# A change to a kernel

A Trainium2 kernel in raw Bass for eight cores. Each change is traced through the code before it is run; then its result is given, and at the end why.

## The inputs

From the reference program:

~~~python
kernel_name = 'mk_prb_d2_jaxref_1024_1e7640'
~~~

The reference program's inputs, by name, type and shape, before any split over the cores:

~~~text
L0_attn_x: float32 [8, 2048, 1024]
L0_attn_W_in: float32 [2048, 1024]
L0_attn_W_state: float32 [128, 1024]
L0_attn_W_dt: float32 [128, 1024]
L0_attn_b_dt: float32 [128]
L0_attn_A_log: float32 [128]
L0_attn_W_C: float32 [1024, 128]
L0_attn_D: float32 [1024]
L0_attn_W_out: float32 [1024, 1024]
L0_ffn_gate_w: float32 [8, 1024]
L0_ffn_w_gate: float32 [4096, 1024]
L0_ffn_w_up: float32 [4096, 1024]
L0_ffn_w_down: float32 [1024, 4096]
L0_ffn_A1: float32 [8, 16, 1024]
L0_ffn_B1: float32 [8, 4096, 16]
L0_ffn_A3: float32 [8, 16, 1024]
L0_ffn_B3: float32 [8, 4096, 16]
L0_ffn_A2: float32 [8, 16, 4096]
L0_ffn_B2: float32 [8, 1024, 16]
L1_attn_log_lambda: float32 [1024]
L1_attn_b_w: float32 [1024, 1024]
L1_attn_b_b: float32 [1024]
L1_attn_c_w: float32 [1024, 1024]
L1_attn_c_b: float32 [1024]
L1_ffn_gate_w: float32 [16, 1024]
L1_ffn_w1: float32 [16, 1024, 512]
L1_ffn_w2: float32 [16, 512, 1024]
L1_ffn_w3: float32 [16, 1024, 512]
L1_ffn_ws1: float32 [1024, 1024]
L1_ffn_ws2: float32 [1024, 1024]
L1_ffn_ws3: float32 [1024, 1024]
~~~

## The kernel

This version passes the check below. Parts that the changes do not touch are left out, as marked.

~~~python
import numpy as np
from contextlib import ExitStack
import concourse.bass as bass
import concourse.mybir as mybir
# ... lines 5 to 10 stand in the diff
AX = mybir.AxisListType
T = 2048
D = 1024
NT = T // 128
NTB = 4
NDC = 8
NFC = 32
E0, E1, R = 8, 16, 16
# ... lines 19 to 24 stand in the diff
    def __init__(self, handle, at):
        self.handle, self.at, self.total = handle, at, 0
    def inc(self, key, by=1):
        self.total += by
        self.at[key] = self.total
        return self.handle, by
    def val(self, key):
        return self.handle, self.at.get(key, 1)
# ... lines 33 to 35 left out
def _prep_weights(ins):
# ... lines 37 to 51 left out
    for k, nm in enumerate(("L0_ffn_w_gate", "L0_ffn_w_up")):
        wg = ins[nm].reshape(32, 128, 8, 128)
        st[:, :, k * 1024:(k + 1) * 1024] = wg.transpose(0, 3, 2, 1).reshape(32, 128, 1024)
    for k, nm in enumerate(("L0_ffn_B1", "L0_ffn_B3")):
# ... lines 56 to 77 left out
    v[:, 26] = 1e-5
# ... lines 79 to 89 stand in the diff
    return {k: np.ascontiguousarray(a, dtype=f) for k, a in w.items()}
_W_SHAPES = {
    "wun": [128, 8192], "wga": [128, 8192], "wsd": [128, 2048], "wc": [128, 1024],
    "wot": [128, 8192], "a13": [128, 2048], "gw0": [128, 64], "gw1": [128, 128],
# ... lines 94 to 100 stand in the diff
    values = {}
    _program(values)
    return _program(values)
def _program(values):
    nc = bass.Bass("TRN2", target_bir_lowering=False)
    x = nc.dram_tensor("x", [T, D], F32, kind="ExternalInput").ap()
    W = {nm: nc.dram_tensor(nm, sh, F32, kind="ExternalInput").ap()
         for nm, sh in _W_SHAPES.items()}
    out = nc.dram_tensor("out", [T, D], F32, kind="ExternalOutput").ap()
# ... lines 110 to 116 stand in the diff
    m_sp = nc.dram_tensor("m_sp", [128, 2048], BF16, kind="Internal").ap()
    w0_sp = nc.dram_tensor("w0_sp", [128, 1024], F32, kind="Internal").ap()
    with ExitStack() as ctx:
        def sem(nm):
            return Count(ctx.enter_context(nc.semaphore(nm)), values.setdefault(nm, {}))
        top = 16512
        O_XNT = top
        O_WD = O_XNT + 32 * KB
        O_R = O_WD + 64 * KB
        O_STR = O_R + 64 * KB
# ... lines 127 to 129 left out
        O_RING = O_W0 + 4 * KB
        O_B2 = O_RING + 7 * KB
        O_XST1 = O_B2 + 2 * KB
        O_XNB1 = O_XST1 + 4 * KB
        O_SMALL = O_XNB1 + 2 * KB
        def at(nm, off, shape, dt=BF16):
            return nc.alloc_sbuf_tensor_at(nm, shape, dt, offset=off)
# ... lines 137 to 181 left out
        MM = [MALL[:, 1024 * k:1024 * k + 1024] for k in range(2)]
# ... lines 183 to 188 left out
        XST = [at("XST0", O_RING, [128, D], F32), at("XST1", O_XST1, [128, D], F32)]
        XNB = [at("XNB0", O_RING + 4 * KB, [128, D]), at("XNB1", O_XNB1, [128, D])]
# ... lines 191 to 208 stand in the diff
        PR = at("PR1", OG + 3 * KB, [128, 4, NT, 16], F32)
        PROD = at("PROD1", OG + 7 * KB, [128, 4, NT, 16], F32)
# ... lines 211 to 213 left out
        OG2 = OG + 11 * KB + 512
# ... lines 215 to 220 left out
        RK = at("RK1", OG2 + 1152, [128, 4, NT], F32)
        STK = at("STK1", OG2 + 1408, [128, 4, NT], F32)
# ... lines 223 to 248 stand in the diff
        VC = {"bdt": 0, "alog": 1, "dcol": 2, "ll": 10, "bb": 18, "eps": 26, "negrate": 27,
              "lam": 28, "oml": 36, "omlbb": 44, "t0": 52, "t1": 53, "rank16": 56, "rank8": 64,
              "rank4": 68}
        def vc(nm, w=1, j=0):
# ... lines 253 to 255 left out
        con_v = sem("constants_by_vector")
# ... lines 257 to 263 stand in the diff
        rs_ready = sem("rstd_step")
# ... lines 265 to 303 left out
        ac_ready = sem("act_ready")
        zm_v = sem("z_mixed")
        xp_in = [sem(f"x1p_tile_in{i}") for i in range(2)]
        dn_full = sem("down_in_psum")
# ... lines 308 to 312 left out
        xt1_full = sem("xn1_transposed_in_psum")
# ... lines 314 to 321 stand in the diff
        h_ready = sem("h_scanned")
        log1_full = sem("logits1_in_psum")
        log1_kept = sem("logits1_kept")
        g1_v = sem("gating1_step_by_vector")
# ... lines 326 to 333 stand in the diff
        ss_ready = sem("shared_silu_ready")
        sa_ready = sem("shared_act_ready")
        ew_in = [sem(f"expert_weights_in{i}") for i in range(NS)]
        xr_in = [sem(f"block_rows_in{i}") for i in range(2)]
        rt_full = sem("block_rows_transposed_in_psum")
        rt_ready = sem("block_rows_transposed")
        e1_full = sem("expert_h1_in_psum")
        e3_full = sem("expert_h3_in_psum")
        es_ready = sem("expert_silu_ready")
        ea_ready = sem("expert_rows_act_ready")
        at_full = sem("expert_act_transposed_in_psum")
# ... lines 345 to 353 stand in the diff
        def U(h, fc, tb2):
            return (h * NFC + fc) * 2 + tb2
        NU = 2 * NFC
        def sync_program(sync):
            sync.dma_start(out=vcon[:, :], in_=W["vcon"]).then_inc(*con_in.inc("vcon", 16))
            sync.dma_start(out=ident[:, :], in_=W["ident"]).then_inc(*con_in.inc("ident", 16))
# ... lines 360 to 368 left out
            for i in range(NT):
# ... lines 370 to 372 left out
                if i + 4 < NT:
                    sync.wait_ge(*xp_out[i % 4].val(i))
                    sync.dma_start(out=XS[i % 4][:, :], in_=x[(i + 4) * 128:(i + 5) * 128, :]
# ... lines 376 to 388 stand in the diff
                    sync.dma_start(out=XST[t % 2][:, :], in_=x1p[i * 128:(i + 1) * 128, :]
                                   ).then_inc(*xp_in[t % 2].inc(i, 16))
                if h == 1:
                    sync.wait_ge(*x1_out[1].val(7))
                    sync.wait_ge(*xn1_ready.val(7))
                    sync.wait_ge(*xn_out[1].val(7))
                load_x1p(1)
                sync.wait_ge(*ac_ready.val(U(h, NFC - 1, 1)))
                sync.wait_ge(*zz_full.val((U(h, NFC - 1, 1), 1)))
                sync.wait_ge(*zm_v.val((h, 1, 5)))
                load_x1p(0)
                if h == 0:
# ... lines 401 to 408 stand in the diff
                    sync.dma_start(out=x1d[i * 128:(i + 1) * 128, :], in_=XST[t % 2][:, :]
                                   ).then_inc(*x1_out[t % 2].inc(i, 16))
                    sync.wait_ge(*xn1_ready.val(i))
                    sync.dma_start(out=xnd[i * 128:(i + 1) * 128, :], in_=XNB[t % 2][:, :]
                                   ).then_inc(*xn_out[t % 2].inc(i, 16))
                    if t + 2 < 8:
                        sync.wait_ge(*x1_out[t % 2].val(i))
                        load_x1p(t + 2)
                if h == 0:
# ... lines 418 to 457 stand in the diff
                               ).then_inc(*p_out[i % 2].inc(i, 16))
                sync.wait_ge(*p_out[i % 2].val(i))
# ... lines 460 to 470 stand in the diff
                               in_=W["wd"][:, fc * 1024:(fc + 2) * 1024]).then_inc(*wd_in.inc(0, 16))
        def cast_expert(pool, n):
            e, (nm, off) = n // 3, (("w1", 0), ("w3", 4096), ("w2", 8192))[n % 3]
            pool.dma_start(out=wcat[e * 128:(e + 1) * 128, off:off + 4096], in_=W[nm][e]
                           ).then_inc(*wcat_out.inc(0, 16))
        def load_expert(pool, s, j):
            b = s * SL + j
            pool.indirect_dma_start(out=EW[s][:, :], out_offset=None, in_=wcat,
# ... lines 479 to 488 stand in the diff
# ... lines 489 to 491 left out
            pool.dma_start(out=WC[:, :], in_=W["wc"]).then_inc(*w_in["wc"].inc(0, 16))
# ... lines 493 to 511 left out
            for h in range(2):
                for fc in range(NFC):
                    n = h * NFC + fc
                    if n >= 3:
                        p = n - 3
                        pool.wait_ge(*zz_full.val((U(p // NFC, p % NFC, 1), 1)))
# ... lines 518 to 521 left out
                        if h == 0 and fc == 7:
                            for i in range(4):
# ... lines 524 to 572 stand in the diff
# ... lines 573 to 659 left out
            for n, (ec, tb) in enumerate(XB_ORDER):
                act.wait_ge(*xb_full.val(n))
# ... lines 662 to 666 left out
# ... lines 667 to 692 stand in the diff
                    act.activation(ES[p % 2][:, :], PS[1 + p % 2][:, :], AF.Silu).then_inc(*es_ready.inc(p))
# ... lines 694 to 705 stand in the diff
            if n >= 3:
                act.wait_ge(*a_ready.val(n - 3))
            if n == 4 * NFC:
                act.wait_ge(*x1_out[0].val(6))
                act.wait_ge(*xn_out[0].val(6))
            act.activation(SR[n % 3][:, :], PS[i % 2][:, :], AF.Silu).then_inc(*s_ready.inc(n))
        def ln1_scalar(act, i):
# ... lines 713 to 720 left out
# ... lines 721 to 728 stand in the diff
        def tensor_program(pe):
# ... lines 730 to 741 left out
            def fold():
                pe.wait_ge(*w_in["wsd"].val(0))
                pe.wait_ge(*w_in["wun"].val(0))
                for k in range(4):
                    for q in range(2):
                        dc = 2 * k + q
# ... lines 748 to 999 left out
        def layer1(pe):
# ... lines 1001 to 1009 left out
# ... lines 1010 to 1029 stand in the diff
                    m = pe.matmul(PS[ic % 2][:, :], lhsT=WS1[:, dc, ic * 128:(ic + 1) * 128],
                                  rhs=XNT[:, dc, tb * 512:(tb + 1) * 512], start=dc == 0, stop=dc == 7)
                m.then_inc(*s1_full.inc((tb, ic)))
# ... lines 1033 to 1039 stand in the diff
            def rows_transposed(p):
                pe.wait_ge(*xr_in[p % 2].val(p))
# ... lines 1042 to 1048 stand in the diff
                m.then_inc(*rt_full.inc(p))
            def first(p, lo, bank, full):
                w = EW[p % NS]
                for dc in range(8):
                    m = pe.matmul(PS[bank][:, :], lhsT=XRT[p % 2][:, dc, :],
# ... lines 1054 to 1062 stand in the diff
                        pe.wait_ge(*es_ready.val(p - 2))
                    first(p, 0, 1 + p % 2, e1_full)
                if p > 0:
                    pe.wait_ge(*ea_ready.val(p - 1))
                    if p >= 2:
                        pe.wait_ge(*at_ready.val(p - 2))
                    for ic in range(4):
# ... lines 1070 to 1103 stand in the diff
            vec.wait_ge(*con_in.val("ident"))
# ... lines 1105 to 1108 left out
            vec.tensor_tensor(vc("t1"), vc("t1"), vc("t0"), OP.add).then_inc(*con_v.inc("softplus"))
# ... lines 1110 to 1303 left out
        def down_vector(vec, h):
# ... lines 1305 to 1321 left out
            for t in range(8):
# ... lines 1323 to 1325 left out
                for dh in range(2):
                    n = 2 * i + dh
                    cols = slice(dh * 512, dh * 512 + 512)
# ... lines 1329 to 1349 left out
        def layer1_vector(vec):
            vec.wait_ge(*log1_full.val(15))
            vec.tensor_copy(SC[:, 0:8, :], LG1[:, :, :]).then_inc(*log1_kept.inc("h0"))
# ... lines 1353 to 1386 stand in the diff
                                   OP.mult, OP.add).then_inc(*h_ready.inc(ec))
        def top4(vec):
            def step(nm, instr):
                instr.then_inc(*g1_v.inc(nm))
                vec.wait_ge(*g1_v.val(nm))
# ... lines 1392 to 1423 left out
                step(("X", k), vec.scalar_tensor_tensor(CU[:, :, :], PR[:, k, :, :], -4.0, CU[:, :, :],
                                                        OP.mult, OP.add))
            step("sel", vec.tensor_scalar(SELB[:, :, :], CU[:, :, :], 0.0, None, OP.is_lt))
        def places(vec):
            def step(nm, instr):
                instr.then_inc(*g1_v.inc(nm))
# ... lines 1430 to 1436 stand in the diff
                                           first_rows.unsqueeze(1).broadcast_to([128, 16, 16]), OP.is_gt))
            step("blocks", vec.tensor_reduce(NBK[:, :], NBT[:, :, :], AX.X, OP.add))
            step("ends", vec.tensor_tensor_scan(END[:, :], one.broadcast_to([128, 16]), NBK[:, :], 0.0,
                                                OP.mult, OP.add))
            step("starts", vec.tensor_tensor(STA[:, :], END[:, :], NBK[:, :], OP.subtract))
            ranks = PS[5][:, 0:256].rearrange("p (t e) -> p t e", t=NT, e=16)
            step("rk0", vec.tensor_tensor(PROD[:, :, :, :], PR[:, :, :, :], of_slot(ranks), OP.mult))
            step("rk1", vec.tensor_reduce(RK[:, :, :], PROD[:, :, :, :], AX.X, OP.add))
            step("st0", vec.tensor_tensor(PROD[:, :, :, :], PR[:, :, :, :],
                                          STA[:, :].unsqueeze(1).unsqueeze(1).broadcast_to([128, 4, NT, 16]),
# ... lines 1447 to 1452 stand in the diff
            same = NEQ[:, :, :].rearrange("p s j -> p (s j)")
            step("eb0", vec.tensor_tensor(EBT[:, :, :], END[:, :].unsqueeze(1).broadcast_to([128, NB, 16]),
                                          block.unsqueeze(2).broadcast_to([128, NB, 16]), OP.is_le))
            step("eb", vec.tensor_reduce(flat, EBT[:, :, :], AX.X, OP.add))
            step("first", vec.memset(NEQ[:, :, 0:1], 0.0))
            step("same", vec.tensor_tensor(NEQ[:, :, 1:SL], EB[:, :, 1:SL], EB[:, :, 0:SL - 1], OP.is_equal))
            step("row", vec.tensor_scalar(flat, flat, 128.0, part, OP.mult, OP.add))
            step("wix", vec.scalar_tensor_tensor(WIX[:, :], same, float(NOT_IN), flat, OP.mult, OP.add))
        def shared_vector(vec, tb):
            if tb == 0:
                vec.wait_ge(*xb_full.val(31))
                vec.wait_ge(*h_ready.val(7))
            for ic in range(8):
# ... lines 1466 to 1472 stand in the diff
            x_ = XT[i % 2]
            for dh in range(2):
# ... lines 1475 to 1489 stand in the diff
            block.sync(sync_program)
            block.scalar(scalar_program)
# ... lines 1492 to 1507 left out
~~~

## The check

Each version is built for the chip and then run in the instruction-level simulator with its race detector on. The run must end, and the outputs must be finite and agree with the reference within bounds. A version can fail by a data race, a semaphore race, a deadlock, NaN or inf, wrong values, a read of memory that it has not written, or a refusal by the build. The simulator fills memory that was never written with NaN and refuses most reads of bytes that still belong to an earlier tile.

## Change 1, to the kernel above

~~~diff
--- before.py
+++ after.py
@@ -5,6 +5,7 @@
 from concourse.bass_utils import run_bass_kernel_spmd
 F32 = mybir.dt.float32
 BF16 = mybir.dt.bfloat16
+F16 = mybir.dt.float16
 U32 = mybir.dt.uint32
 AF = mybir.ActivationFunctionType
 OP = mybir.AluOpType
@@ -19,6 +20,7 @@
 KB = 1024
 NS, SL = 4, 20
 NB = NS * SL
+NP = NB - 1
 NOT_IN = 8192
 DT_TOP = float(np.log(np.expm1(10.0)))
 class Count:
@@ -79,11 +81,12 @@
     v[:, 56:72] = np.arange(16, 0, -1)
     w["vcon"] = v
     w["ident"] = np.eye(128, dtype=f)
-    g = np.zeros((128, 128), f)
+    g = np.zeros((128, 192), f)
     g[:, 0:16] = 128 * np.arange(16)
-    g[:, 16:96] = np.arange(80)
-    g[:, 96] = np.arange(128)
-    g[:, 97] = 1
+    g[:, 16] = np.arange(128)
+    g[:, 17] = 1
+    g[:, 32:48] = 128 * np.arange(16)[None, :] + np.arange(128)[:, None]
+    g[:, 64:192] = np.arange(128)
     w["gcon"] = g
     w["tri"] = np.triu(np.ones((128, 128), f), 1)
     w["ones"] = np.ones((128, 128), f)
@@ -94,7 +97,7 @@
     "st": [32, 128, 2432], "wd": [128, 32768], "b2": [128, 1024],
     "bw": [128, 8192], "cw": [128, 8192], "ws1": [128, 8192], "ws3": [128, 8192],
     "ws2": [128, 8192], "w1": [16, 128, 4096], "w3": [16, 128, 4096],
-    "w2": [16, 128, 4096], "cb": [1, 1024], "gcon": [128, 128], "tri": [128, 128],
+    "w2": [16, 128, 4096], "cb": [1, 1024], "gcon": [128, 192], "tri": [128, 128],
     "ones": [128, 128], "vcon": [128, 80], "ident": [128, 128],
 }
 def build():
@@ -110,7 +113,6 @@
     x1p = nc.dram_tensor("x1p", [T, D], F32, kind="Internal").ap()
     x1d = nc.dram_tensor("x1d", [T, D], F32, kind="Internal").ap()
     xnd = nc.dram_tensor("xnd", [T, D], BF16, kind="Internal").ap()
-    xsd = nc.dram_tensor("xsd", [NB * 128, D], BF16, kind="Internal").ap()
     ysd = nc.dram_tensor("ysd", [NB * 128, D], F32, kind="Internal").ap()
     wcat = nc.dram_tensor("wcat", [E1 * 128, 12288], BF16, kind="Internal").ap()
     xa_sp = nc.dram_tensor("xa_sp", [128, 4096], BF16, kind="Internal").ap()
@@ -191,18 +193,14 @@
         BW = at("BW", O_STR, [128, 8, 1024])
         V = [at(f"V{i}", O_R + 8 * KB * i, [128, T], F32) for i in range(4)]
         H1 = at("H1", O_R + 32 * KB, [128, 8, T])
-        WS1 = at("WS1", O_WD, [128, 8, 1024])
-        WS3 = at("WS3", O_WD + 16 * KB, [128, 8, 1024])
-        XN1 = at("XN1", O_WD + 32 * KB, [128, NT, D])
-        SHA = [at(f"SHA{i}", (O_STR + 8 * KB * i) if i < 2 else (O_R + 8 * KB * i), [128, 8, 512])
-               for i in range(4)]
-        SS = [at(f"SS{i}", O_RING + KB * i, [128, 512]) for i in range(3)]
+        WS1 = at("WS1", O_STR + 22 * KB, [128, 8, 1024])
+        WS3 = at("WS3", O_WD + 48 * KB, [128, 8, 1024])
+        SHA = [at(f"SHA{i}", o, [128, 8, 512]) for i, o in enumerate(
+            (O_STR, O_XNT + 48 * KB, O_XNT + 72 * KB, O_XNT + 96 * KB))]
         LG1 = at("LG1", O_SMALL + 1472, [128, 8, 16], F32)
-        ZERO = at("ZERO", O_XNB1, [128, D])
-        GC = at("GC", O_RING + 6 * KB, [128, 128], F32)
-        TRI = at("TRI", O_RING + 6 * KB + 512, [128, 128])
-        ONE = at("ONE", O_RING + 6 * KB + 768, [128, 128])
-        OG = O_STR + 16 * KB
+        R1 = at("R1", O_WD, [128, 4, NT, 128], F16)
+        B1 = at("B1", O_WD + 16 * KB, [128, 4, NT, NB], F16)
+        OG = O_WD + 26 * KB
         SC = at("SC1", OG, [128, NT, 16], F32)
         CU = at("CU1", OG + KB, [128, NT, 16], F32)
         E1Q = at("EQ1", OG + 2 * KB, [128, NT, 16], F32)
@@ -223,26 +221,36 @@
         NBK = at("NBK1", OG2 + 1664, [128, 16], F32)
         END = at("END1", OG2 + 1728, [128, 16], F32)
         STA = at("STA1", OG2 + 1792, [128, 16], F32)
+        QQ = at("QQ1", OG2 + 1856, [128, 4, NT], F32)
+        RR = at("RR1", OG2 + 2112, [128, 4, NT], F32)
+        BL = at("BL1", OG2 + 2368, [128, 4, NT], F32)
         EB = at("EB1", OG2, [128, NS, SL], F32)
         NEQ = at("NEQ1", OG2 + 320, [128, NS, SL], F32)
+        OC = O_WD + 41 * KB
+        GC = at("GC", OC, [128, 192], F32)
+        TRI = at("TRI", OC + KB, [128, 128])
+        ONE = at("ONE", OC + KB + 256, [128, 128])
+        SS = [at(f"SS{i}", OC + (2 + i) * KB, [128, 512]) for i in range(3)]
         CK = at("CK1", O_SMALL + 1472, [128, 4, NT], F32)
         POS = at("POS1", O_SMALL + 1728, [128, 4, NT], U32)
         WIX = at("WIX1", O_SMALL + 2272, [128, NB], U32)
-        OS = (O_WD + 32 * KB, O_WD + 56 * KB, O_XNT + 40 * KB, O_XNT)
-        EW = [at(f"EW{i}", o, [128, 12288]) for i, o in enumerate(OS)]
-        OB = O_STR + 16 * KB
+        IDX = at("IDX1", O_XNB1 + 1280, [128, NB], U32)
+        EW = [at(f"EW{i}", O_WD + 24 * KB * i, [128, 12288]) for i in range(NS)]
+        OB = O_STR + 8 * KB
         XR = [at(f"XR{i}", OB + 2 * KB * i, [128, D]) for i in range(2)]
         XRT = [at(f"XRT{i}", OB + (4 + 2 * i) * KB, [128, 8, 128]) for i in range(2)]
         ES = [at(f"ES{i}", OB + (8 + i) * KB, [128, 512]) for i in range(2)]
         EA = [at(f"EA{i}", OB + (10 + i) * KB, [128, 512]) for i in range(2)]
         EAT = [at(f"EAT{i}", OB + (12 + i) * KB, [128, 4, 128]) for i in range(2)]
-        YB = [at(f"YB{i}", OB + (14 + 4 * i) * KB, [128, D], F32) for i in range(2)]
-        CB = at("CB", OB + 22 * KB, [128, D], F32)
-        CW = at("CW", O_XNT + 24 * KB, [128, 8, 1024])
-        WS2 = at("WS2", O_WD + 32 * KB, [128, 8, 1024])
-        XT = [at(f"XT{i}", O_WD + (48 + 4 * i) * KB, [128, D], F32) for i in range(2)]
-        YG = [at(f"YG{i}", (O_WD + (56 + 4 * i) * KB) if i < 6 else (O_XNT + (40 + 4 * (i - 6)) * KB),
-                 [128, D], F32) for i in range(12)]
+        YB = [at(f"YB{i}", O_STR + (38 + 2 * i) * KB, [128, 512], F32) for i in range(3)]
+        WS3B = at("WS3B", O_WD, [128, 8, 1024])
+        CW = at("CW", O_WD + 24 * KB, [128, 8, 1024])
+        WS2 = at("WS2", O_WD + 48 * KB, [128, 8, 1024])
+        NYG = 7
+        YG = [at(f"YG{i}", (O_WD + (72 + 4 * i) * KB) if i < 6 else OB, [128, D], F32) for i in range(NYG)]
+        XT = [at(f"XT{i}", OB + (4 + 4 * i) * KB, [128, D], F32) for i in range(2)]
+        CB = at("CB", O_STR + 38 * KB, [128, D], F32)
+        S2R = [at(f"SP{i}", O_STR + (42 + i) * KB, [128, 512]) for i in range(3)]
         PS = [ctx.enter_context(nc.psum_tensor(f"PS{i}", [128, 512], F32)) for i in range(8)]
         def pb(i):
             return PS[i][:, :].bitcast(BF16)
@@ -257,7 +265,7 @@
         idb_ready = sem("identity_cast")
         w_in = {nm: sem("in_" + nm) for nm in
                 ("gw0", "gw1", "wun", "wsd", "wga", "wc", "wot", "a13", "b2", "bw", "cw",
-                 "ws1", "ws3", "ws2", "tri", "ones")}
+                 "ws1", "ws3", "ws3b", "ws2", "tri", "ones")}
         wd_in = sem("in_wd")
         xs_in = [sem(f"x_tile_in{i}") for i in range(8)]
         x_stats = sem("x_stats")
@@ -314,8 +322,6 @@
         xnt1_ready = sem("xnt1_ready")
         x1_out = [sem(f"x1_stored{i}") for i in range(2)]
         xn_out = [sem(f"xn1_stored{i}") for i in range(2)]
-        zero_ready = sem("zeros_ready")
-        zeros_out = sem("rows_zeroed")
         wcat_out = sem("expert_weights_cast")
         xb_full = sem("xb_in_psum")
         v_ready = sem("v_ready")
@@ -326,8 +332,8 @@
         g1_s = sem("gating1_step_by_scalar")
         gcon_in = sem("routing_constants_in")
         rank_full = sem("ranks_in_psum")
-        xn1_in = sem("xn1_rows_in")
-        rows_out = sem("rows_scattered")
+        b1_ready = sem("blocks_one_hot")
+        inv_full = sem("tokens_of_rows_in_psum")
         cb_in = sem("c_b_in")
         s1_full = sem("shared_h1_in_psum")
         s3_full = sem("shared_h3_in_psum")
@@ -345,9 +351,9 @@
         at_ready = sem("expert_act_transposed")
         ey_full = sem("expert_out_in_psum")
         ey_ready = sem("expert_out_kept")
-        y_out = [sem(f"expert_out_stored{i}") for i in range(2)]
+        y_out = [sem(f"expert_out_stored{i}") for i in range(3)]
         xt_in = [sem(f"x1_tile_in{i}") for i in range(2)]
-        yg_in = [sem(f"expert_rows_in{i}") for i in range(12)]
+        yg_in = [sem(f"expert_rows_in{i}") for i in range(NYG)]
         p_full = sem("layer1_out_in_psum")
         p_v = sem("layer1_out_step")
         p_out = [sem(f"out_stored{i}") for i in range(2)]
@@ -376,13 +382,6 @@
                                    ).then_inc(*xs_in[i % 4].inc(("again", i + 4), 16))
             for i in range(4):
                 sync.wait_ge(*xp_out[i].val(12 + i))
-            sync.wait_ge(*zero_ready.val(0))
-            flat = xsd.rearrange("(p r) d -> p (r d)", p=128)
-            for c in range(10):
-                sync.dma_start(out=flat[:, c * 8192:(c + 1) * 8192].rearrange("p (r d) -> p r d", r=8, d=D),
-                               in_=ZERO[:, :].unsqueeze(1).broadcast_to([128, 8, D])
-                               ).then_inc(*zeros_out.inc(0, 16))
-            sync.wait_ge(*zeros_out.val(0))
             for h in range(2):
                 def load_x1p(t):
                     i = 8 * h + t
@@ -401,8 +400,6 @@
                     sync.wait_ge(*spill.val(("xa",)))
                     sync.dma_start(out=XAALL[:, :], in_=xa_sp).then_inc(*xa_in.inc(0, 16))
                     sync.dma_start(out=W0B[:, :], in_=w0_sp).then_inc(*w0_in.inc(0, 16))
-                else:
-                    sync.dma_start(out=GC[:, :], in_=W["gcon"]).then_inc(*gcon_in.inc(0, 16))
                 for t in range(8):
                     i = 8 * h + t
                     sync.wait_ge(*x1_ready.val(2 * i + 1))
@@ -418,40 +415,25 @@
                     sync.wait_ge(*dn_full.val(15))
                     sync.dma_start(out=MALL[:, :], in_=m_sp).then_inc(*m_in.inc(0, 16))
             sync.wait_ge(*dn_full.val(31))
-            sync.wait_ge(*xn_out[0].val(14))
-            sync.wait_ge(*xn_out[1].val(15))
-            for i in range(NT):
-                sync.dma_start(out=XN1[:, i, :], in_=xnd[i * 128:(i + 1) * 128, :]
-                               ).then_inc(*xn1_in.inc(0, 16))
-            sync.wait_ge(*rows_out.val(0))
-            sync.wait_ge(*g1_v.val("c"))
-            sync.wait_ge(*g1_v.val("wix"))
-            sync.wait_ge(*x1_out[0].val(14))
-            sync.wait_ge(*x1_out[1].val(15))
-            sync.wait_ge(*sa_ready.val(31))
-            sync.dma_start(out=CB[:, :], in_=W["cb"].broadcast_to([128, D])).then_inc(*cb_in.inc(0, 16))
-            def load_rows(p):
+            sync.dma_start(out=GC[:, :], in_=W["gcon"]).then_inc(*gcon_in.inc(0, 16))
+            for i in range(2):
+                sync.wait_ge(*x1_out[i].val(14 + i))
+                sync.wait_ge(*xn_out[i].val(14 + i))
+            for p in range(NP):
                 b = (p % NS) * SL + p // NS
-                sync.dma_start(out=XR[p % 2][:, :], in_=xsd[b * 128:(b + 1) * 128, :]
-                               ).then_inc(*xr_in[p % 2].inc(p, 16))
-            def store_rows(p):
-                b = (p % NS) * SL + p // NS
-                sync.wait_ge(*ey_ready.val((p, 1)))
-                sync.dma_start(out=ysd[b * 128:(b + 1) * 128, :], in_=YB[p % 2][:, :]
-                               ).then_inc(*y_out[p % 2].inc(p, 16))
-            load_rows(0)
-            load_rows(1)
-            for p in range(NB):
-                if p + 2 < NB:
-                    sync.wait_ge(*rt_full.val(p))
-                    load_rows(p + 2)
-                if p > 0:
-                    store_rows(p - 1)
-            store_rows(NB - 1)
-            sync.wait_ge(*ey_full.val((NB - 4, 1)))
+                for dh in range(2):
+                    n = 2 * p + dh
+                    sync.wait_ge(*ey_ready.val(n))
+                    sync.dma_start(out=ysd[b * 128:(b + 1) * 128, dh * 512:(dh + 1) * 512], in_=YB[n % 3][:, :]
+                                   ).then_inc(*y_out[n % 3].inc(n, 16))
+            sync.wait_ge(*ea_ready.val(NP - 1))
+            sync.wait_ge(*at_ready.val(NP - 1))
             for i in range(2):
                 sync.dma_start(out=XT[i][:, :], in_=x1d[i * 128:(i + 1) * 128, :]
                                ).then_inc(*xt_in[i].inc(i, 16))
+            for n in range(2 * NP - 3, 2 * NP):
+                sync.wait_ge(*y_out[n % 3].val(n))
+            sync.dma_start(out=CB[:, :], in_=W["cb"].broadcast_to([128, D])).then_inc(*cb_in.inc(0, 16))
             for i in range(NT):
                 sync.wait_ge(*p_v.val((i, "y3")))
                 sync.dma_start(out=out[i * 128:(i + 1) * 128, :], in_=XT[i % 2][:, :]
@@ -460,11 +442,11 @@
                 if i + 2 < NT:
                     sync.dma_start(out=XT[i % 2][:, :], in_=x1d[(i + 2) * 128:(i + 3) * 128, :]
                                    ).then_inc(*xt_in[i % 2].inc(i + 2, 16))
-        def load_w(pool, nm, dst, n, by):
+        def load_w(pool, nm, dst, n, by, signal=None):
             flat = dst[:, :, :].rearrange("p a b -> p (a b)")
             for c in range(0, n, by):
                 pool.dma_start(out=flat[:, c:c + by], in_=W[nm][:, c:c + by]
-                               ).then_inc(*w_in[nm].inc(0, 16))
+                               ).then_inc(*w_in[signal or nm].inc(0, 16))
         def load_wd(pool, lo, hi):
             for fc in range(lo, hi, 2):
                 pool.dma_start(out=WD[:, fc:fc + 2, :].rearrange("p a b -> p (a b)"),
@@ -479,10 +461,10 @@
                                     in_offset=bass.IndirectOffsetOnAxis(ap=WIX[:, b:b + 1], axis=0),
                                     bounds_check=last_row[0], oob_is_err=False
                                     ).then_inc(*ew_in[s].inc(j, 16))
+        CAST_AT = list(range(14, NFC, 3)) + list(range(NFC + 4, 2 * NFC, 3))
         last_row = []
         def gpsimd_program(pool):
             last_row.append(pool.to_reg(E1 * 128 - 1))
-            pool.memset(ZERO[:, :], 0.0).then_inc(*zero_ready.inc(0))
             pool.wait_ge(*xs_in[3].val(3))
             load_w(pool, "wsd", WSD, 2048, 2048)
             load_w(pool, "wun", WUN, 8192, 2048)
@@ -524,49 +506,75 @@
                                 pool.wait_ge(*xp_out[i].val(12 + i))
                         if h == 0 and 7 <= fc < 11:
                             load_wd(pool, 24 + 2 * (fc - 7), 26 + 2 * (fc - 7))
-                        if 12 <= n < 60:
-                            cast_expert(pool, n - 12)
+                        if n in CAST_AT:
+                            cast_expert(pool, CAST_AT.index(n))
+                        if n == NFC + 2:
+                            for t in range(8):
+                                pool.wait_ge(*dn_full.val(2 * t + 1))
+                                cast_expert(pool, len(CAST_AT) + 2 * t)
+                                cast_expert(pool, len(CAST_AT) + 2 * t + 1)
             pool.wait_ge(*zz_full.val((U(1, NFC - 1, 1), 1)))
             load_w(pool, "bw", BW, 8192, 2048)
-            pool.wait_ge(*ac_ready.val(U(1, NFC - 1, 1)))
+            done = len(CAST_AT) + 16
+            for n in range(done, 48):
+                pool.wait_ge(*dn_full.val(17 + 2 * ((n - done) // 2)))
+                cast_expert(pool, n)
+            pool.wait_ge(*dn_full.val(31))
             pool.dma_start(out=TRI[:, :], in_=W["tri"]).then_inc(*w_in["tri"].inc(0, 16))
             pool.dma_start(out=ONE[:, :], in_=W["ones"]).then_inc(*w_in["ones"].inc(0, 16))
-            pool.wait_ge(*dn_full.val(31))
+            pool.wait_ge(*x1_out[0].val(14))
+            pool.wait_ge(*xn_out[0].val(14))
             load_w(pool, "ws1", WS1, 8192, 2048)
             load_w(pool, "ws3", WS3, 8192, 2048)
-            pool.wait_ge(*xn1_in.val(0))
-            pool.wait_ge(*zeros_out.val(0))
-            pool.wait_ge(*g1_v.val("pos"))
-            for k in range(4):
-                for i in range(NT):
-                    pool.indirect_dma_start(out=xsd, out_offset=bass.IndirectOffsetOnAxis(
-                        ap=POS[:, k, i:i + 1], axis=0), in_=XN1[:, i, :], in_offset=None
-                    ).then_inc(*rows_out.inc(0, 16))
+            pool.wait_ge(*g1_v.val("b1"))
+            pool.tensor_tensor(B1[:, :, :, :], B1[:, :, :, :],
+                               GC[:, 32:48].unsqueeze(1).unsqueeze(3).broadcast_to([128, 4, NT, NB]), OP.mult
+                               ).then_inc(*b1_ready.inc(0))
+            def load_rows(p):
+                b = (p % NS) * SL + p // NS
+                pool.indirect_dma_start(out=XR[p % 2][:, :], out_offset=None, in_=xnd,
+                                        in_offset=bass.IndirectOffsetOnAxis(ap=IDX[:, b:b + 1], axis=0)
+                                        ).then_inc(*xr_in[p % 2].inc(p, 16))
             pool.wait_ge(*g1_v.val("wix"))
             pool.wait_ge(*wcat_out.val(0))
-            pool.wait_ge(*rows_out.val(0))
+            pool.wait_ge(*inv_full.val(0))
+            pool.wait_ge(*g1_v.val("idx"))
+            pool.wait_ge(*xb_full.val(31))
+            for i in range(2):
+                pool.wait_ge(*xn_out[i].val(14 + i))
+                load_rows(i)
             load_expert(pool, 0, 0)
+            pool.wait_ge(*sa_ready.val(7))
+            pool.wait_ge(*ss_ready.val(7))
+            load_expert(pool, 1, 0)
             pool.wait_ge(*h_ready.val(7))
-            load_expert(pool, 1, 0)
-            pool.wait_ge(*s3_full.val((3, 7)))
+            pool.wait_ge(*s3_full.val((0, 7)))
             load_expert(pool, 2, 0)
             load_expert(pool, 3, 0)
-            load_w(pool, "cw", CW, 8192, 2048)
-            for p in range(NS, NB):
-                pool.wait_ge(*ey_full.val((p - NS, 1)))
-                load_expert(pool, p % NS, p // NS)
-            pool.wait_ge(*ey_full.val((NB - 4, 1)))
-            load_w(pool, "ws2", WS2, 8192, 2048)
-            for i in range(2):
-                pool.wait_ge(*y_out[i].val(NB - 2 + i))
+            for p in range(NP):
+                if p + 2 < NP:
+                    pool.wait_ge(*rt_full.val(p))
+                    load_rows(p + 2)
+                if 1 <= p and p + 3 < NP:
+                    pool.wait_ge(*ey_full.val(2 * (p - 1) + 1))
+                    load_expert(pool, (p + 3) % NS, (p + 3) // NS)
+            for s, nm, dst in ((3, "", None), (0, "ws3", WS3B), (1, "cw", CW), (2, "ws2", WS2)):
+                if dst is not None:
+                    last = max(p for p in range(NP) if p % NS == s)
+                    pool.wait_ge(*ey_full.val(2 * last + 1))
+                    load_w(pool, nm, dst, 8192, 2048, "ws3b" if nm == "ws3" else nm)
+            for n in range(2 * NP - 3, 2 * NP):
+                pool.wait_ge(*y_out[n % 3].val(n))
+            pool.wait_ge(*ey_full.val(2 * NP - 1))
+            pool.wait_ge(*rt_full.val(NP - 1))
             for i in range(NT):
                 for k in range(4):
                     n = 4 * i + k
-                    if n >= 12:
-                        pool.wait_ge(*p_v.val(((n - 12) // 4, f"y{(n - 12) % 4}")))
-                    pool.indirect_dma_start(out=YG[n % 12][:, :], out_offset=None, in_=ysd,
+                    if n >= NYG:
+                        pool.wait_ge(*p_v.val(((n - NYG) // 4, f"y{(n - NYG) % 4}")))
+                    pool.indirect_dma_start(out=YG[n % NYG][:, :], out_offset=None, in_=ysd,
                                             in_offset=bass.IndirectOffsetOnAxis(ap=POS[:, k, i:i + 1], axis=0)
-                                            ).then_inc(*yg_in[n % 12].inc(n, 16))
+                                            ).then_inc(*yg_in[n % NYG].inc(n, 16))
         def scalar_program(act):
             act.wait_ge(*con_in.val("ident"))
             act.activation(vc("t0"), vc("alog"), AF.Abs).then_inc(*con_s.inc("abs"))
@@ -667,26 +675,33 @@
                 if n == 3:
                     act.wait_ge(*g1_v.val("shift"))
                     act.activation(SC[:, :, :], SC[:, :, :], AF.Exp).then_inc(*g1_s.inc("exp"))
-            for n in range(32):
-                act.wait_ge(*s1_full.val((n // 8, n % 8)))
-                if n >= 3:
-                    act.wait_ge(*sa_ready.val(n - 3))
-                elif n == 0:
-                    act.wait_ge(*x1_out[0].val(14))
-                    act.wait_ge(*xn_out[0].val(14))
-                act.activation(SS[n % 3][:, :], PS[n % 2][:, :], AF.Silu).then_inc(*ss_ready.inc(n))
-            act.wait_ge(*rows_out.val(0))
-            act.wait_ge(*g1_v.val("c"))
-            act.wait_ge(*g1_v.val("wix"))
+            def shared_silu(tb):
+                ring = SS if tb == 0 else S2R
+                for ic in range(8):
+                    n = 8 * tb + ic
+                    act.wait_ge(*s1_full.val((tb, ic)))
+                    if n >= 3:
+                        act.wait_ge(*sa_ready.val(n - 3))
+                    elif n == 0:
+                        act.wait_ge(*dn_full.val(31))
+                    if n == 8:
+                        act.wait_ge(*y_out[(2 * NP - 1) % 3].val(2 * NP - 1))
+                        act.wait_ge(*y_out[(2 * NP - 2) % 3].val(2 * NP - 2))
+                        act.wait_ge(*xr_in[(NP - 1) % 2].val(NP - 1))
+                        act.wait_ge(*xr_in[(NP - 2) % 2].val(NP - 2))
+                    act.activation(ring[n % 3][:, :], PS[n % 2][:, :], AF.Silu).then_inc(*ss_ready.inc(n))
+            shared_silu(0)
             def rows_transposed(p):
                 act.wait_ge(*rt_full.val(p))
                 if p >= 2:
                     act.wait_ge(*e3_full.val(p - 2))
+                else:
+                    act.wait_ge(*xb_full.val(31))
                 act.copy(XRT[p % 2][:, :, :], pb(0).rearrange("p (c t) -> p c t", c=8, t=128)
                          ).then_inc(*rt_ready.inc(p))
             rows_transposed(0)
-            for p in range(NB + 1):
-                if p < NB:
+            for p in range(NP + 1):
+                if p < NP:
                     act.wait_ge(*e1_full.val(p))
                     if p >= 2:
                         act.wait_ge(*ea_ready.val(p - 2))
@@ -694,12 +709,14 @@
                 if p > 0:
                     act.wait_ge(*at_full.val(p - 1))
                     if p >= 3:
-                        act.wait_ge(*ey_full.val((p - 3, 1)))
+                        act.wait_ge(*ey_full.val(2 * (p - 3) + 1))
                     act.copy(EAT[(p - 1) % 2][:, :, :],
                              pb(5)[:, 0:512].rearrange("p (c t) -> p c t", c=4, t=128)
                              ).then_inc(*at_ready.inc(p - 1))
-                if p + 1 < NB:
+                if p + 1 < NP:
                     rows_transposed(p + 1)
+            for tb in range(1, NTB):
+                shared_silu(tb)
         def silu_unit(act, i, k):
             n = 2 * i + k
             act.wait_ge(*(d1_full if k else c1_full).val(i))
@@ -721,8 +738,6 @@
             if i % 8 >= 2:
                 act.wait_ge(*xt1_full.val(i - 2))
                 act.wait_ge(*xn_out[p].val(i - 2))
-            elif i == 1:
-                act.wait_ge(*zeros_out.val(0))
             act.activation(XNB[p][:, :], XST[p][:, :], AF.Identity, bias=NM1[:, p:p + 1],
                            scale=RS1[:, p:p + 1]).then_inc(*xn1_ready.inc(i))
         XB_ORDER = [(0, 0), (0, 1), (0, 2), (0, 3)] + [(ec, tb) for ec in range(1, 8) for tb in range(4)]
@@ -1010,20 +1025,36 @@
             ranks(pe)
             for n in range(16, 32):
                 xb(pe, n)
+            pe.wait_ge(*g1_v.val("r1"))
+            pe.wait_ge(*b1_ready.val(0))
+            for k in range(4):
+                for i in range(NT):
+                    m = pe.matmul(PS[7][:, 0:NB], lhsT=R1[:, k, i, :], rhs=B1[:, k, i, :],
+                                  start=k + i == 0, stop=k == 3 and i == NT - 1)
+            m.then_inc(*inv_full.inc(0))
             pe.wait_ge(*w_in["ws1"].val(0))
             pe.wait_ge(*w_in["ws3"].val(0))
             for n in range(27, 32):
                 pe.wait_ge(*v_ready.val(XB_ORDER[n]))
-            for tb in range(NTB):
-                shared(pe, tb)
+            shared(pe, 0, WS3)
             experts(pe)
+            pe.wait_ge(*w_in["ws3b"].val(0))
+            shared(pe, 1, WS3B)
             pe.wait_ge(*w_in["cw"].val(0))
             pe.wait_ge(*w_in["ws2"].val(0))
-            for n in range(32):
-                out1(pe, n)
-        def shared(pe, tb):
+            for tb in range(NTB):
+                pe.wait_ge(*sa_ready.val(8 * tb + 7))
+                for n in range(8 * tb, 8 * tb + 8):
+                    out1(pe, n)
+                if tb + 2 < NTB:
+                    shared(pe, tb + 2, WS3B)
+        def shared(pe, tb, w3):
             for ic in range(8):
                 n = 8 * tb + ic
+                if n == 8:
+                    pe.wait_ge(*rt_ready.val(NP - 1))
+                    pe.wait_ge(*es_ready.val(NP - 1))
+                    pe.wait_ge(*ea_ready.val(NP - 1))
                 if n >= 2:
                     pe.wait_ge(*ss_ready.val(n - 2))
                 for dc in range(8):
@@ -1033,7 +1064,7 @@
                 if n >= 2:
                     pe.wait_ge(*sa_ready.val(n - 2))
                 for dc in range(8):
-                    m = pe.matmul(PS[2 + ic % 2][:, :], lhsT=WS3[:, dc, ic * 128:(ic + 1) * 128],
+                    m = pe.matmul(PS[2 + ic % 2][:, :], lhsT=w3[:, dc, ic * 128:(ic + 1) * 128],
                                   rhs=XNT[:, dc, tb * 512:(tb + 1) * 512], start=dc == 0, stop=dc == 7)
                 m.then_inc(*s3_full.inc((tb, ic)))
         def experts(pe):
@@ -1042,7 +1073,7 @@
                 if p >= 1:
                     pe.wait_ge(*rt_ready.val(p - 1))
                 else:
-                    pe.wait_ge(*ss_ready.val(31))
+                    pe.wait_ge(*ss_ready.val(7))
                 for dc in range(8):
                     m = pe.transpose(pb(0)[:, dc * 128:(dc + 1) * 128], XR[p % 2][:, dc * 128:(dc + 1) * 128],
                                      identb[:, :])
@@ -1054,9 +1085,9 @@
                                   rhs=w[:, lo + dc * 512:lo + (dc + 1) * 512], start=dc == 0, stop=dc == 7)
                 m.then_inc(*full.inc(p))
             rows_transposed(0)
-            pe.wait_ge(*sa_ready.val(31))
-            for p in range(NB + 1):
-                if p < NB:
+            pe.wait_ge(*sa_ready.val(7))
+            for p in range(NP + 1):
+                if p < NP:
                     pe.wait_ge(*ew_in[p % NS].val(p // NS))
                     pe.wait_ge(*rt_ready.val(p))
                     if p >= 2:
@@ -1070,34 +1101,35 @@
                         m = pe.transpose(pb(5)[:, ic * 128:(ic + 1) * 128],
                                          EA[(p - 1) % 2][:, ic * 128:(ic + 1) * 128], identb[:, :])
                     m.then_inc(*at_full.inc(p - 1))
-                if p < NB:
+                if p + 1 < NP:
+                    rows_transposed(p + 1)
+                if p < NP:
                     if p >= 2:
                         pe.wait_ge(*ea_ready.val(p - 2))
                     first(p, 4096, 3 + p % 2, e3_full)
                 if p > 0:
                     pe.wait_ge(*at_ready.val(p - 1))
                     for dh in range(2):
+                        n = 2 * (p - 1) + dh
                         if p >= 2:
-                            pe.wait_ge(*ey_ready.val((p - 2, dh)))
+                            pe.wait_ge(*ey_ready.val(n - 2))
                         for ic in range(4):
                             lo = 8192 + ic * 1024 + dh * 512
                             m = pe.matmul(PS[6 + dh][:, :], lhsT=EAT[(p - 1) % 2][:, ic, :],
                                           rhs=EW[(p - 1) % NS][:, lo:lo + 512], start=ic == 0, stop=ic == 3)
-                        m.then_inc(*ey_full.inc((p - 1, dh)))
-                if p + 1 < NB:
-                    rows_transposed(p + 1)
+                        m.then_inc(*ey_full.inc(n))
         def out1(pe, n):
             i, dh = n // 2, n % 2
             if n >= 4:
                 pe.wait_ge(*p_v.val(((n - 4) // 2, f"p{n % 2}")))
             else:
-                pe.wait_ge(*rt_ready.val(NB - 1))
-                pe.wait_ge(*ea_ready.val(NB - 1))
+                pe.wait_ge(*at_ready.val(NP - 1))
+                pe.wait_ge(*ey_ready.val(2 * NP - 1))
             for ec in range(8):
-                pe.matmul(PS[n % 4][:, :], lhsT=H1[:, ec, i * 128:(i + 1) * 128],
+                pe.matmul(PS[4 + n % 4][:, :], lhsT=H1[:, ec, i * 128:(i + 1) * 128],
                           rhs=CW[:, ec, dh * 512:(dh + 1) * 512], start=ec == 0, stop=False)
             for ic in range(8):
-                m = pe.matmul(PS[n % 4][:, :], lhsT=SHA[i // 4][:, ic, (i % 4) * 128:(i % 4 + 1) * 128],
+                m = pe.matmul(PS[4 + n % 4][:, :], lhsT=SHA[i // 4][:, ic, (i % 4) * 128:(i % 4 + 1) * 128],
                               rhs=WS2[:, ic, dh * 512:(dh + 1) * 512], start=False, stop=ic == 7)
             m.then_inc(*p_full.inc(n))
         def vector_program(vec):
@@ -1353,34 +1385,39 @@
             vec.tensor_copy(SC[:, 8:16, :], PS[5][:, 0:128].rearrange("p (a b) -> p a b", a=8, b=16)
                             ).then_inc(*log1_kept.inc(1))
             top4(vec)
-            for ec in range(4):
+            scan1(vec, 0)
+            scan1(vec, 1)
+            places(vec)
+            for ec in range(2, 6):
                 scan1(vec, ec)
-            places(vec)
-            for ec in range(4, 8):
+            vec.wait_ge(*inv_full.val(0))
+            vec.wait_ge(*xn_out[1].val(15))
+            vec.tensor_copy(IDX[:, :], PS[7][:, 0:NB]).then_inc(*g1_v.inc("idx"))
+            for ec in range(6, 8):
                 scan1(vec, ec)
-            for tb in range(NTB):
-                shared_vector(vec, tb)
-            for p in range(NB + 1):
-                if p < NB:
+            shared_vector(vec, 0)
+            for p in range(NP + 1):
+                if p < NP:
                     vec.wait_ge(*es_ready.val(p))
                     vec.wait_ge(*e3_full.val(p))
                     if p >= 2:
                         vec.wait_ge(*at_full.val(p - 2))
-                    elif p == 0:
-                        vec.wait_ge(*rows_out.val(0))
                     vec.tensor_tensor(EA[p % 2][:, :], PS[3 + p % 2][:, :], ES[p % 2][:, :], OP.mult
                                       ).then_inc(*ea_ready.inc(p))
                 if p > 0:
-                    q = p - 1
-                    if q >= 2:
-                        vec.wait_ge(*y_out[q % 2].val(q - 2))
                     for dh in range(2):
-                        vec.wait_ge(*ey_full.val((q, dh)))
-                        vec.tensor_copy(YB[q % 2][:, dh * 512:(dh + 1) * 512], PS[6 + dh][:, :]
-                                        ).then_inc(*ey_ready.inc((q, dh)))
+                        n = 2 * (p - 1) + dh
+                        if n >= 3:
+                            vec.wait_ge(*y_out[n % 3].val(n - 3))
+                        vec.wait_ge(*ey_full.val(n))
+                        vec.tensor_copy(YB[n % 3][:, :], PS[6 + dh][:, :]).then_inc(*ey_ready.inc(n))
+            shared_vector(vec, 1)
             vec.wait_ge(*cb_in.val(0))
-            for i in range(NT):
-                out1_vector(vec, i)
+            for tb in range(NTB):
+                for i in range(4 * tb, 4 * tb + 4):
+                    out1_vector(vec, i)
+                if tb + 2 < NTB:
+                    shared_vector(vec, tb + 2)
         def scan1(vec, ec):
             vec.wait_ge(*v_ready.val((ec, 3)))
             vec.tensor_tensor_scan(H1[:, ec, :], vc("lam", 1, ec).broadcast_to([128, T]), V[ec % 4][:, :], 0.0,
@@ -1430,7 +1467,7 @@
                 vec.wait_ge(*g1_v.val(nm))
             def of_slot(a):
                 return a.unsqueeze(1).broadcast_to([128, 4, NT, 16])
-            first_rows, block, part, one = GC[:, 0:16], GC[:, 16:96], GC[:, 96:97], GC[:, 97:98]
+            first_rows, block, part, one = GC[:, 0:16], GC[:, 64:64 + NB], GC[:, 16:17], GC[:, 17:18]
             vec.wait_ge(*gcon_in.val(0))
             vec.wait_ge(*rank_full.val(0))
             step("full", vec.tensor_tensor(NBT[:, :, :], PS[6][:, 0:16].unsqueeze(2).broadcast_to([128, 16, 16]),
@@ -1447,6 +1484,19 @@
                                           OP.mult))
             step("st1", vec.tensor_reduce(STK[:, :, :], PROD[:, :, :, :], AX.X, OP.add))
             step("pos", vec.scalar_tensor_tensor(POS[:, :, :], STK[:, :, :], 128.0, RK[:, :, :], OP.mult, OP.add))
+            over = PROD[:, :, :, 0:15]
+            step("over", vec.tensor_tensor(over, RK[:, :, :].unsqueeze(3).broadcast_to([128, 4, NT, 15]),
+                                           GC[:, 1:16].unsqueeze(1).unsqueeze(1).broadcast_to([128, 4, NT, 15]),
+                                           OP.is_ge))
+            step("q", vec.tensor_reduce(QQ[:, :, :], over, AX.X, OP.add))
+            step("blk", vec.tensor_tensor(BL[:, :, :], STK[:, :, :], QQ[:, :, :], OP.add))
+            vec.tensor_tensor(B1[:, :, :, :], block.unsqueeze(1).unsqueeze(1).broadcast_to([128, 4, NT, NB]),
+                              BL[:, :, :].unsqueeze(3).broadcast_to([128, 4, NT, NB]), OP.is_equal
+                              ).then_inc(*g1_v.inc("b1"))
+            step("rr", vec.scalar_tensor_tensor(RR[:, :, :], QQ[:, :, :], -128.0, RK[:, :, :], OP.mult, OP.add))
+            vec.tensor_tensor(R1[:, :, :, :], GC[:, 64:192].unsqueeze(1).unsqueeze(1).broadcast_to([128, 4, NT, 128]),
+                              RR[:, :, :].unsqueeze(3).broadcast_to([128, 4, NT, 128]), OP.is_equal
+                              ).then_inc(*g1_v.inc("r1"))
             step("c0", vec.tensor_tensor(PROD[:, :, :, :], PR[:, :, :, :], of_slot(SC[:, :, :]), OP.mult))
             step("c", vec.tensor_reduce(CK[:, :, :], PROD[:, :, :, :], AX.X, OP.add))
             flat = EB[:, :, :].rearrange("p s j -> p (s j)")
@@ -1466,7 +1516,7 @@
                 n = 8 * tb + ic
                 vec.wait_ge(*ss_ready.val(n))
                 vec.wait_ge(*s3_full.val((tb, ic)))
-                vec.tensor_tensor(SHA[tb][:, ic, :], PS[2 + ic % 2][:, :], SS[n % 3][:, :], OP.mult
+                vec.tensor_tensor(SHA[tb][:, ic, :], PS[2 + ic % 2][:, :], (SS if tb == 0 else S2R)[n % 3][:, :], OP.mult
                                   ).then_inc(*sa_ready.inc(n))
         def out1_vector(vec, i):
             vec.wait_ge(*xt_in[i % 2].val(i))
@@ -1475,15 +1525,15 @@
                 n = 2 * i + dh
                 cols = slice(dh * 512, dh * 512 + 512)
                 vec.wait_ge(*p_full.val(n))
-                vec.tensor_tensor(x_[:, cols], PS[n % 4][:, :], x_[:, cols], OP.add
+                vec.tensor_tensor(x_[:, cols], PS[4 + n % 4][:, :], x_[:, cols], OP.add
                                   ).then_inc(*p_v.inc((i, f"p{dh}")))
             vec.wait_ge(*p_v.val((i, "p1")))
             vec.tensor_tensor(x_[:, :], x_[:, :], CB[:, :], OP.add).then_inc(*p_v.inc((i, "cb")))
             vec.wait_ge(*p_v.val((i, "cb")))
             for k in range(4):
                 n = 4 * i + k
-                vec.wait_ge(*yg_in[n % 12].val(n))
-                vec.scalar_tensor_tensor(x_[:, :], YG[n % 12][:, :], CK[:, k, i:i + 1], x_[:, :], OP.mult, OP.add
+                vec.wait_ge(*yg_in[n % NYG].val(n))
+                vec.scalar_tensor_tensor(x_[:, :], YG[n % NYG][:, :], CK[:, k, i:i + 1], x_[:, :], OP.mult, OP.add
                                          ).then_inc(*p_v.inc((i, f"y{k}")))
                 vec.wait_ge(*p_v.val((i, f"y{k}")))
         with nc.Block() as block:
~~~

### Trace

1. The hunks, in order:
- F16, `NP = NB - 1` (79), and a wider `gcon` (192 columns).
- `xsd` is dropped.
- SBUF map: WS1, WS3, SHA, R1, B1, OG, GC, SS, IDX, EW, OB, YB (three [128,512]), WS3B, CW, WS2, seven YG, XT, CB and S2R are placed.
- Semaphores `ws3b`, `b1_ready`, `inv_full`, three `y_out`, seven `yg_in`; the zeroing and scatter ones go.
- Sync: zeroing, XN1 loads and row loads go; half-row stores from YB come.
- Pool: casts respaced, B1 product, row gathers from `xnd`, later weight loads.
- Act: silu split around the experts. PE: inverse-permutation matmuls in PS[7], expert order, out1 in banks 4 to 7. Vector: one-hots, IDX, YB ring of three.

2. Block count. 8192 slots over 16 experts give at most 64 + 15 = 79 blocks, so dropping block 79 is sound, and no POS points into it.

3. Inverse map. R1 is 4*16*128*2 = 16 KiB at O_WD; B1 is 4*16*80*2 = 10 KiB at O_WD+16K, ending at O_WD+26K = OG. Token numbers reach 2047, exact in fp16. PE waits `g1_v.val("r1")` and `b1_ready.val(0)`. Unfilled rows sum to 0, so they gather token 0, a legal row. Pool touches only SBUF in the B1 product. The vector engine copies PS[7] after `inv_full.val(0)`. Closed.

4. Could IDX block the scans? Pass `n = 31` of xb is channel group 7, whose V[3] is freed by `h_ready` of group 3. Groups 2 to 5 are scanned before `vec.wait_ge(*inv_full.val(0))`. No cycle.

5. Casts. CAST_AT has 6 + 10 = 16 entries; `n == NFC + 2` adds 16; the tail runs 32 to 47 with `dn_full` 17 to 31. All 48 are issued, and the wcat wait takes their total.

6. Expert slots. EW0 (O_WD+0..24K) overwrites R1 and part of B1: `inv_full` is waited. EW1 (24..48K) covers the rest of B1, OG, GC and SS: `sa_ready.val(7)` and `ss_ready.val(7)` are waited. EW2 covers WS3 and V0: `h_ready.val(7)` and `s3_full.val((0, 7))`. EW3 covers V1 to V3, already scanned. Pool at p = 1 loads expert block 4 after `ey_full.val(1)`, block 0's last read; at p = 75 it loads 78 after `ey_full.val(149)`. Closed.

7. Expert pipeline. At p = 2, act's transpose copy for block 3 waits `e3_full.val(1)`, the last reader of XRT[1]. PS[5] is reused after `at_ready`, EA after `at_full.val(p - 2)`. PE's earlier `rows_transposed(p + 1)` waits `rt_ready.val(p)`, and act reaches that without needing e3 of p. No cycle.

8. Does anything order the first YB writes after tile 15's `x1d` store, which reads XST1? The lines setting O_W0 are left out, but the addresses are bounded. SBUF leaves 229376 - 16512 = 212864 bytes; O_STR is 160 KiB in, and SMALL needs at least 2592 bytes after XNB1's 2 KiB. XNB1 is therefore at most about O_STR+43.3K, and XST1 sits 4 KiB below. WS1 ends at O_STR+38K with waits for slot 0's stores only, so an XST1 above that is the consistent reading; it then overlaps YB (38..44K). Only sync is printed waiting `x1_out[1].val(15)`. The vector's n = 0 write waits only `ey_full.val(0)`, whose printed chain carries `xn_out[1].val(15)` but not that store. This is a suspect, limited by the unseen offset and left-out lines.

9. The S2R ring needs no unseen offset. YB0 is O_STR+38..40K, YB1 40..42K, YB2 42..44K. S2R0 is 42..43K, S2R1 43..44K, S2R2 44..45K. So S2R0 and S2R1 lie on YB2. Which store last reads YB2? Stores run n = 0 to 157 with slot `n % 3`: 157 is slot 1, 156 slot 0, 155 slot 2.

10. What does act wait for at `n == 8`? `y_out[(2 * NP - 1) % 3].val(2 * NP - 1)` is `y_out[1]` at 157, and the next is `y_out[0]` at 156. Neither is `y_out[2]` at 155. With 80 blocks the pair would have been 159 (slot 0) and 158 (slot 2); with 79 it misses the slot that matters.

11. Is 155 covered some other way? At n = 9, act writes S2R[0] after `s1_full.val((1, 1))` and `sa_ready.val(6)`. PE reaches shared 1 after `ws3b`, `rt_ready`, `es_ready` and `ea_ready`. Pool loads ws3b after `ey_full` of block 76, before its own `y_out` loop. The vector would wait `y_out[2].val(155)` only at n = 158, which does not exist. Sync waits it before CB, but the vector takes `cb_in` after `shared_vector(vec, 1)`. n = 10 waits `sa_ready.val(7)`, also older. No semaphore path from store 155 to the S2R writes exists.

12. Does queue order help? Stores 155, 156 and 157 share sync's queue. The Trainium skill's DMA page says a later descriptor's completion on one engine's queue implies earlier ones have finished reading, yet it also says completion is not FIFO per issuing engine and gives the completion semaphore as the ordering to use. A detector that follows semaphores sees a DMA read of YB2 and an act write to the same bytes unordered; one that honours queue reads would let it pass.

13. Remaining places. CB waits all three stores; YG6 on XR waits `rt_full.val(78)`; XT waits `ea_ready` and `at_ready`; IDX under S2R2 is covered by the two `xr_in` waits. out1's banks 4 to 7 wait `at_ready` and `ey_ready`, and its order after `ea_ready.val(78)` comes through shared 1.

14. Weighing: arithmetic, deadlock and slot reuse close. Two write-after-read gaps remain, the YB first writes over XST1 and, more definite, S2R over YB2. The first to be met would be an unordered access to SBUF; the doubt is whether the detector credits queue order.

Verdict before the run: it fails with a data race (chance of passing: 32 in 100).

### Result

The version failed with a data race.

~~~text
RaceCondition: Single-core race (core 0)
WRITE(WS1_125) without proper synchronization with prior op READ(XNB0_117) which is PE instruction #5129, but this WRITE is only synchronized with PE instructions through #5128. The current op is SDMA packets on SWDGE queue 0 (qPoolDynamic) engines 0,1,2,3,4,5,6,7,8,9,10,11,12,13,14,15 (#158 on engine 0).
Prior Instruction I-13144 :  PE Matmult out=[dt.bfloat16@PS6_set:[[1024, 128], [1, 128]]] in=[dt.bfloat16@identb_s_45_set:[[128, 128], [1, 128]], dt.bfloat16@XNB0_117_set:[[1024, 128], [1, 128]]] start_tensor_calc=True stop_tensor_calc=True is_transpose=True tile_size=(128, 128) tile_position=(0, 0) 
Current Instruction I-18725 :  PL DMACopy out=[dt.bfloat16@WS1_125_set+6144:[[8192, 128], [1, 2048]]] in=[dt.float32@ws1_set+6144:[[8192, 128], [1, 2048]]] queue=qPoolDynamic mode=Copy oob_is_err=True cce_op=AluOpType.bypass single_packet=False ant_dge_precooked=False  update:S[in_ws1]+=16
~~~

## Trying a fix

The message sets Pool's ws1 DMA, chunk +6144 of WS1_125, against PE instruction #5129, a transpose reading XNB0_117; Pool is ordered after PE only through #5128. The change moved WS1 to O_STR + 22 KB, so that chunk covers O_STR+34..38K, where XNB0 must lie. Pool waits dn_full.val(31), x1_out[0].val(14) and xn_out[0].val(14). The last two cover DMA reads; none covers the transposes of tile 14, likely issued after the last down matmul. xt1_full.val(14), the count act takes before rewriting XNB, supplies the order directly before load_w. The same slip stands twice more: store 155 still reads YB2 when act writes S2R (steps 9 to 11), and tile 15's x1d store reads XST1, likely under YB (step 8). Each gets its completion count.

~~~diff
--- before.py
+++ after.py
@@ -525,4 +525,5 @@
             pool.wait_ge(*x1_out[0].val(14))
             pool.wait_ge(*xn_out[0].val(14))
+            pool.wait_ge(*xt1_full.val(14))
             load_w(pool, "ws1", WS1, 8192, 2048)
             load_w(pool, "ws3", WS3, 8192, 2048)
@@ -688,4 +689,5 @@
                         act.wait_ge(*y_out[(2 * NP - 1) % 3].val(2 * NP - 1))
                         act.wait_ge(*y_out[(2 * NP - 2) % 3].val(2 * NP - 2))
+                        act.wait_ge(*y_out[(2 * NP - 3) % 3].val(2 * NP - 3))
                         act.wait_ge(*xr_in[(NP - 1) % 2].val(NP - 1))
                         act.wait_ge(*xr_in[(NP - 2) % 2].val(NP - 2))
@@ -1397,4 +1399,5 @@
                 scan1(vec, ec)
             shared_vector(vec, 0)
+            vec.wait_ge(*x1_out[1].val(15))
             for p in range(NP + 1):
                 if p < NP:
~~~

Pool now starts ws1 only after PE has read tile 14 out of XNB0, and that transpose needs nothing from ws1, so no cycle forms. The act and vector waits name stores that sync issues without needing the later writes. No count or address changes. The risk is a left-out key of xt1_full, or another early fault over the relocated buffers or PSUM bank 7 that this stop hid. Most printed reuse closes on a recount. Chance of passing: 77 in 100.

The patched version passed the check.

The run confirms that Pool needed PE's count before loading `WS1`; the patched version was not run on a chip. The first wait cures the fault. The YB and S2R waits add more order than needed.

"The same slip stands twice more" is false: `xn_out[1].val(15)` and stores 156 and 157, already waited for, follow those reads on the same rings. The `XST1` overlap rests on left-out lines. "the count act takes before rewriting XNB" is false of 14: act's `xt1_full.val(i - 2)` stops at 13.

## Why change 1 failed

The rule is the checker's: a write must be ordered after every prior read of the same bytes, and a wait for a tile's stores does not by itself cover PE's read of it. In the old kernel `WS1` lay at `O_WD`, clear of `XNB0`. The Trainium skill's TensorE page says matmuls complete in program order, so a count on the tile's last transpose covers the others.

A chip would be exposed too: the code orders nothing between this DMA and that transpose, and the Trainium skill's SBUF page gives them separate ports, so PE could transpose weights in place of activations (not run).

The trace in hindsight. A data race was forecast, but from a wrong cause: steps 8 to 12 blamed YB over `XST1` and S2R over YB2. Step 8 noted that WS1 has "waits for slot 0's stores only" but did not ask about the PE transpose, the other reader of `XNB0`. Step 13 lists the remaining places without `WS1` on `XNB0`, so step 14's "slot reuse close" came too early.

Step 14's "Two write-after-read gaps remain" is false. Within one ring a later packet's write comes after an earlier packet's read, and these stores, alike in their 128 rows, use the same rings. That settles step 12's doubt. The patched version adds waits at both places, so its pass does not test this. Step 8 rested on left-out lines for `O_W0`; the message supports its estimate. Steps 2 to 7 recount correctly.

To carry over. When a buffer is moved onto a staging tile, list every reader of that tile, PE transposes included, and find what orders the new write after each, such as a wait, an explicit drain, the order within one ring, or an order that follows from a wait, as from one on a later store on the same rings. Waits for the tile's stores do not by themselves cover PE's reads.
